# A change to a kernel

A Trainium2 kernel in raw Bass. Each change is traced through the code before it is run; then its result is given, and at the end why.

## The inputs

From the reference program:

~~~python
kernel_name = 'mk_gnn_ffn_d1_gnn_r8_6b59af'
~~~

The reference program's inputs, by name, type and shape:

~~~text
x: float32 [1250, 512]
src: int32 [20000]
dst: int32 [20000]
L0_gnn_Wq: float32 [512, 2048]
L0_gnn_bq: float32 [2048]
L0_gnn_Wk: float32 [512, 2048]
L0_gnn_bk: float32 [2048]
L0_gnn_Wv: float32 [512, 2048]
L0_gnn_bv: float32 [2048]
L0_gnn_Wskip: float32 [512, 2048]
L0_gnn_bskip: float32 [2048]
L0_gnn_Wlin: float32 [2048, 512]
L0_gnn_blin: float32 [512]
L0_gnn_gamma: float32 [512]
L0_gnn_beta: float32 [512]
L0_ffn_and_w1: float32 [160, 160]
L0_ffn_and_b1: float32 [160]
L0_ffn_and_w2: float32 [160, 160]
L0_ffn_and_b2: float32 [160]
L0_ffn_or_w1: float32 [160, 160]
L0_ffn_or_b1: float32 [160]
L0_ffn_or_w2: float32 [160, 160]
L0_ffn_or_b2: float32 [160]
L0_ffn_xor_w1: float32 [160, 160]
L0_ffn_xor_b1: float32 [160]
L0_ffn_xor_w2: float32 [160, 160]
L0_ffn_xor_b2: float32 [160]
~~~

## The kernel

This version passes the check below. Parts that the changes do not touch are left out, as marked.

~~~python
from contextlib import ExitStack
import numpy as np
import concourse.bass as bass
from concourse import mybir
F32 = mybir.dt.float32
F32R = mybir.dt.float32r
BF16 = mybir.dt.bfloat16
F16 = mybir.dt.float16
I32 = mybir.dt.int32
U16 = mybir.dt.uint16
U8 = mybir.dt.uint8
ALU = mybir.AluOpType
ACT = mybir.ActivationFunctionType
AX_X = mybir.AxisListType.X
N = 1250
E = 20000
D = 512
H = 4
P = 128
R = 125
NT = N // R
ET = E // R
KC = D // P
GT = 2
GC = GT * R
NG = NT // GT
RESULTS = 3
RING = 6
MARGIN = 2
SCALE = 1.0 / float(np.sqrt(D))
MASKED = 1.0e30
EPS = 1e-5
BANK = 512
HID = 160
FEAT = 6
ROUND = 12582912.0
LO_HI_OUT = 80
G_PROD, M_PROD, K_PROD = range(3)
LAST_G = 3 * (H - 1)
COLS = [(0, 512), (512, 512), (1024, N - 1024)]
PLANES = 3
NP = -(-N // PLANES)
PT_GROUPS = [(0, 4), (4, 4), (8, 2)]
def window(d):
    share = ET // NT
    return range(max(0, share * d - MARGIN), min(ET, share * (d + 1) + MARGIN))
def part(d, i):
    w = window(d)
    return w[len(w) * i // KC:len(w) * (i + 1) // KC]
def operands(p):
    h, kind = divmod(p, 3)
    return [5 * h + 2 * kind + i for i in range(2 if kind < K_PROD else 1)]
def graph_layer(nc, x, src, dst, weights, bias_cols, blin, gamma, beta, mlp_w1, mlp_w2, mlp_b2, out):
    mats = nc.dram_tensor("products", [2 * H, P, 2, KC, D], F32).ap()
    with ExitStack() as ctx:
        at = [(nc.sbuf_base + 63) // 64 * 64]
        sizes = {F32: 4, F32R: 4, I32: 4, BF16: 2, F16: 2, U16: 2}
        def put(name, shape, dt):
            t = nc.alloc_sbuf_tensor_at(name, shape, dt, offset=at[0])
            at[0] += (int(np.prod(shape[1:])) * sizes[dt] + 31) // 32 * 32
            return t
        def sem(name):
            return ctx.enter_context(nc.semaphore(name))
# ... lines 64 to 87 left out
        nib_id = put("nib_id", [P, 16], F32)
# ... lines 89 to 95 left out
        small = ones
# ... lines 97 to 125 left out
        tT = [put(f"tT{i}", [P, 2, KC, GC], F32R) for i in range(2)]
        pT = [put(f"pT{i}", [P, 2, NT, R], F32R) for i in range(2)]
        y = put("y", [P, 2, NT, D], F32R)
        maskb = put("maskb", [P, N], BF16)
        prob = [put(f"prob{i}", [P, N], F32) for i in range(2)]
        assert at[0] <= nc.sbuf_usable_end, at[0] - nc.sbuf_usable_end
        featT = put("featT", [FEAT, 2, R], F32)
        assert at[0] <= nc.sbuf_usable_end, at[0] - nc.sbuf_usable_end
        at[0] = arena
        gamma_bc = put("gamma_bc", [P, D], F32)
        beta_bc = put("beta_bc", [P, D], F32)
        w2_bc = put("w2_bc", [P, 3 * HID], F32)
        w1_sb = put("w1_sb", [FEAT, 3 * HID], F32)
        b2_bc = put("b2_bc", [P, 3], F32)
        xres = put("xres", [P, D], F32)
        xz = [put(f"xz{i}", [P, D], F32) for i in range(RESULTS)]
        assert at[0] <= arena + 2 * KC * D * 4, at[0] - arena
        ps_s = ctx.enter_context(nc.psum_tensor("ps_s", [P, 3 * BANK], F32))
        ps_t = ctx.enter_context(nc.psum_tensor("ps_t", [P, 2, BANK], F32))
        ps_o = ctx.enter_context(nc.psum_tensor("ps_o", [P, BANK], F32))
        ps_r = ctx.enter_context(nc.psum_tensor("ps_r", [P, 2, BANK], F32))
        wbank = [ps_t[:, 0, :], ps_t[:, 1, :], ps_o[:, :], ps_r[:, 0, :]]
        ps_brow = ps_r[0:4, 1, :]
# ... lines 149 to 154 left out
        x_in, edges_in, bias_in, tail_in = sem("x_in"), sem("edges_in"), sem("bias_in"), sem("tail_in")
# ... lines 156 to 160 left out
        prod_done, prod_hi, prod_free = sem("prod_done"), sem("prod_hi"), sem("prod_free")
        ksplit_ready = sem("ksplit_ready")
        uv_done, uv_saved, uvT_done, g0_ready = sem("uv_done"), sem("uv_saved"), sem("uvT_done"), sem("g0_ready")
        cd_rows_done, cd_rows_saved = sem("cd_rows_done"), sem("cd_rows_saved")
        onehot_ready, onehot_used, packed_ready, count_saved = (sem("onehot_ready"), sem("onehot_used"),
                                                                sem("packed_ready"), sem("count_saved"))
        ln_var, ln_rstd, xn_ready = sem("ln_var"), sem("ln_rstd"), sem("xn_ready")
        xt_done, xt_hi, xt_free = sem("xt_done"), sem("xt_hi"), sem("xt_free")
        dve_step = sem("dve_step")
        pool_step = sem("pool_step")
        bias_parts, u_ready, cd_done, cd_ready, total_done, total_ready = (
            sem("bias_parts"), sem("u_ready"), sem("cd_done"), sem("cd_ready"), sem("total_done"),
            sem("total_ready"))
# ... lines 174 to 185 left out
        tail_step = sem("tail_step")
        h_var, h_rstd, h_norm, h_res = sem("h_var"), sem("h_rstd"), sem("h_norm"), sem("h_res")
        z_var, z_rstd, z_norm = sem("z_var"), sem("z_rstd"), sem("z_norm")
        feat_ready, featT_ready, z_final, o_ready = (sem("feat_ready"), sem("featT_ready"), sem("z_final"),
                                                     sem("o_ready"))
        block = ctx.enter_context(nc.Block())
        def last_use(n):
            h, m = divmod(n, 5)
            return 3 * h + (0, 0, 1, 2, 2)[m]
        fill = {}
# ... lines 196 to 207 left out
        def side_fills(last, k):
            if k % 2 and k < NT - 1:
                return [(fill[last, "t", k] + half, k // 2 + 1, half) for half in range(2)]
            if not last and k in (NT, NT + 1):
                return [(8 + k, 0, k - NT)]
            return []
        def rot(h, local):
            return 2 + 20 * h + local
        @block.sync
        def _(sp):
            sp.dma_start(edge_i[0:R, 0, :], src).then_inc(edges_in, 16)
            sp.dma_start(edge_i[0:R, 1, :], dst).then_inc(edges_in, 16)
            for n in range(5 * H):
                if n >= 2:
                    sp.wait_ge(split_ready[n % 2], n // 2)
                sp.dma_start(stage[n % 2][:], weights[n % 5][n // 5]).then_inc(stage_in[n % 2], 16)
                if n == 1:
                    sp.dma_start(bcol[:], bias_cols).then_inc(bias_in, 16)
                    sp.dma_start(acc[0:R, :, :], x.rearrange("(t p) n -> p t n", p=R)).then_inc(x_in, 16)
                    sp.dma_start(srow_bc[0:R, :], blin.partition_broadcast(R)).then_inc(bias_in, 16)
            sp.wait_ge(prod_done, 12 * H)
            for i in range(KC):
                sp.wait_ge(prod_out[i], 32 * H)
            sp.dma_start(gbuf[:].bitcast(F32), mats[0]).then_inc(g_in, 16)
            sp.dma_start(mbuf[:].bitcast(F32), mats[1]).then_inc(m_in, 16)
            for h in range(H - 1):
                sp.wait_ge(rot_done, rot(h, 10))
                sp.dma_start(mbuf[:].bitcast(F32), mats[2 * h + 3]).then_inc(m_in, 16)
                sp.wait_ge(rot_done, rot(h, 18))
                sp.dma_start(gbuf[:].bitcast(F32), mats[2 * h + 2]).then_inc(g_in, 16)
            sp.wait_ge(rot_done, rot(H - 1, 10))
            sp.dma_start(gamma_bc[0:R, :], gamma.partition_broadcast(R)).then_inc(tail_in, 16)
            sp.dma_start(beta_bc[0:R, :], beta.partition_broadcast(R)).then_inc(tail_in, 16)
            sp.dma_start(w2_bc[0:R, :], mlp_w2.partition_broadcast(R)).then_inc(tail_in, 16)
            sp.dma_start(b2_bc[0:R, :], mlp_b2.partition_broadcast(R)).then_inc(tail_in, 16)
            sp.dma_start(w1_sb[:], mlp_w1).then_inc(tail_in, 16)
            for t in range(NT + 4):
                if t < NT:
                    if t >= 1:
                        sp.wait_ge(h_res, t)
                    sp.dma_start(xres[0:R, :], x[R * t:R * t + R, :]).then_inc(xres_in, 16)
                if t >= 4:
                    done = t - 4
                    sp.wait_ge(o_ready, done + 1)
                    sp.dma_start(out[R * done:R * done + R, :],
                                 xz[done % RESULTS][0:R, :]).then_inc(out_done[done % RESULTS], 16)
            for i in range(RESULTS):
                sp.wait_ge(out_done[i], 16 * len(range(i, NT, RESULTS)))
        @block.gpsimd
        def _(pool):
            nc.gpsimd.iota(node_id[0:R, :], [[1, N]], base=0, channel_multiplier=0,
                           allow_small_or_imprecise_dtypes=True).then_inc(ids_ready, 1)
            nc.gpsimd.memset(ones[:], 1.0).then_inc(pool_step, 1)
            nc.gpsimd.memset(ident[:], 0.0).then_inc(pool_step, 1)
            nc.gpsimd.memset(sel[:], 0.0).then_inc(pool_step, 1)
            nc.gpsimd.memset(eps_pow[:], -0.5).then_inc(pool_step, 1)
            nc.gpsimd.memset(big[:], MASKED).then_inc(pool_step, 1)
            nc.gpsimd.memset(bpad[:].bitcast(F32), 0.0).then_inc(pool_step, 1)
            pool.wait_ge(pool_step, 6)
            nc.gpsimd.affine_select(out=ident[:], in_=ident[:], compare_op=ALU.not_equal, fill=1.0, base=0,
                                    pattern=[[-1, P]], channel_multiplier=1).then_inc(consts_ready, 1)
            nc.gpsimd.iota(bits_w[0:R, :], [[0, 4], [-1, 16]], base=16, channel_multiplier=0,
                           allow_small_or_imprecise_dtypes=True).then_inc(consts_ready, 1)
            nc.gpsimd.iota(nib_id[0:R, :], [[1, 16]], base=int(ROUND), channel_multiplier=0,
                           allow_small_or_imprecise_dtypes=True).then_inc(consts_ready, 1)
            nc.gpsimd.affine_select(out=sel[:, 0, :], in_=sel[:, 0, :], compare_op=ALU.is_ge, fill=1.0,
                                    base=-2, pattern=[[0, R]], channel_multiplier=1).then_inc(consts_ready, 1)
            nc.gpsimd.affine_select(out=sel[:, 1, :], in_=sel[:, 1, :], compare_op=ALU.is_ge, fill=1.0,
                                    base=1, pattern=[[0, R]], channel_multiplier=-1).then_inc(consts_ready, 1)
            def store_product(p, i):
                pool.wait_ge(prod_free, 4 * p + i + 1)
                pool.dma_start(mats[2 * (p // 3) + p % 3, :, :, i],
                               prod_parts[:, :, i, :].bitcast(F32)).then_inc(prod_out[i], 16)
            def split_lo(p):
                for n in operands(p):
                    if n % 2:
                        pool.wait_ge(hi_ready[1], n // 2 + 1)
                        nc.gpsimd.tensor_tensor(opnd[n % 4][1][:], stage[1][:], opnd[n % 4][0][:].bitcast(F32),
                                                ALU.subtract).then_inc(split_ready[1], 1)
            steps = [6]
            def link(ins):
                steps[0] += 1
                ins.then_inc(pool_step, 1)
                pool.wait_ge(pool_step, steps[0])
            def factors(t, ready):
                link(nc.gpsimd.tensor_scalar(veps[0:R, t], mv[0:R, t, 1], EPS, None, ALU.add))
                link(nc.gpsimd.tensor_tensor(rstd[0:R, t], veps[0:R, t], eps_pow[0:R, t], ALU.pow))
                link(nc.gpsimd.tensor_tensor(nmr[0:R, t], mv[0:R, t, 0], rstd[0:R, t], ALU.mult))
                nc.gpsimd.tensor_scalar(nmr[0:R, t], nmr[0:R, t], -1.0, None, ALU.mult).then_inc(ready, 1)
            split_lo(0)
            for p in range(3 * H):
                for i in range(KC):
                    if p % 3 != K_PROD:
                        store_product(p, i)
                    if i == 0 and p + 1 < 3 * H:
                        split_lo(p + 1)
                if p == 0:
                    pool.wait_ge(ln_var, 1)
                    factors(slice(0, NT), ln_rstd)
            pool.wait_ge(tail_in, 80)
            for k in range(2, NT + 6):
                if k - 2 < NT:
                    t = k - 2
                    pool.wait_ge(h_var, t + 1)
                    factors(slice(t, t + 1), h_rstd)
                    pool.wait_ge(h_norm, t + 1)
                    a = acc[0:R, t, :]
                    link(nc.gpsimd.tensor_tensor(a, a, gamma_bc[0:R, :], ALU.mult))
                    link(nc.gpsimd.tensor_tensor(a, a, beta_bc[0:R, :], ALU.add))
                    pool.wait_ge(xres_in, 16 * (t + 1))
                    nc.gpsimd.tensor_tensor(a, a, xres[0:R, :], ALU.add).then_inc(h_res, 1)
                if 0 <= k - 3 < NT:
                    pool.wait_ge(z_var, k - 2)
                    factors(slice(k - 3, k - 2), z_rstd)
                if 0 <= k - 6 < NT:
                    t = k - 6
                    pool.wait_ge(z_final, t + 1)
                    nc.gpsimd.tensor_tensor(xz[t % RESULTS][0:R, :], xz[t % RESULTS][0:R, :], acc[0:R, t, :],
                                            ALU.add).then_inc(o_ready, 1)
        @block.scalar
        def _(act):
            def split_hi(p, odd):
                for n in operands(p):
                    if n % 2 == odd:
                        act.wait_ge(stage_in[odd], 16 * (n // 2 + 1))
                        if n >= 4:
                            act.wait_ge(prod_done, 4 * last_use(n - 4) + 4)
                        nc.scalar.activation(opnd[n % 4][0][:], stage[odd][:], ACT.Copy).then_inc(hi_ready[odd], 1)
            def save_counts(d):
                act.wait_ge(onehot_used, sum(len(window(t)) for t in range(d + 1)))
                if d:
                    act.wait_ge(count_saved, (PLANES + 1) * d)
                nc.scalar.activation(packed[0:R, 0:NP], ps_s[0:R, 0:NP], ACT.Copy).then_inc(packed_ready, 1)
                act.wait_ge(packed_ready, d + 1)
                planes = packed[0:R, 0:NP].bitcast(U8).rearrange("p (n b) -> p b n", b=4)
                for b in range(PLANES + 1):
                    to = count[0:R, d, NP * b:NP * b + NP] if b < PLANES else onehot_src[0][0:R, NP + 1:2 * NP + 1]
                    nc.scalar.activation(to, planes[:, b, :], ACT.Copy,
                                         accum_out=planesum[0:R, d, b:b + 1]).then_inc(count_saved, 1)
            act.wait_ge(consts_ready, 1)
            nc.scalar.activation(ident_r[:], ident[:], ACT.Copy).then_inc(consts_ready, 1)
            def save_product_hi(p, i):
                h, kind = divmod(p, 3)
                if kind == K_PROD:
                    if h == H - 1:
                        act.wait_ge(prod_free, 4 * p + i + 1)
                        act.wait_ge(prod_out[i], 32 * H)
                        nc.scalar.activation(prod[0][:, i, :], acc[:, i, :], ACT.Copy).then_inc(prod_hi, 1)
                    return
                act.wait_ge(prod_done, 4 * p + i + 1)
                if p:
                    act.wait_ge(prod_out[i], 16 * (2 * h + kind))
                nc.scalar.activation(prod[0][:, i, :], wbank[i], ACT.Copy).then_inc(prod_hi, 1)
# ... lines 361 to 382 left out
            def mask(n, d):
                nc.scalar.activation(maskb[0:R, :], count[0:R, d, 0:N], ACT.Relu, scale=-MASKED,
                                     bias=big[0:R, 0:1]).then_inc(mask_ready, 1)
            def rotating_hi(h, local, kind, a):
                r = rot(h, local)
                act.wait_ge(rot_done, r + 1)
                if kind == "y":
                    nc.scalar.activation(y[0:R, 0, a, :], ps_r[0:R, local % 2, :], ACT.Copy).then_inc(rot_hi, 1)
                    return
                g, half, head = a
                for j in range(2):
                    c = 2 * half + j
                    ins = nc.scalar.activation(tT[g % 2][:, 0, c, :], ps_r[:, local % 2, GC * j:GC * j + GC],
                                               ACT.Identity, bias=g0[:, head, c:c + 1])
                ins.then_inc(rot_hi, 1)
            def pt_high(h, d, groups):
                for j in groups:
                    a, w = PT_GROUPS[j]
                    m = 3 * (NT * h + d) + j
                    act.wait_ge(pt_done, m + 1)
                    nc.scalar.activation(pT[d % 2][0:R, 0, a:a + w, :],
                                         ps_t[0:R, (3 * d + j) % 2, 0:w * R].rearrange("p (k r) -> p k r", k=w),
                                         ACT.Copy).then_inc(pt_hi, 1)
            def tail(k):
                if 0 <= k - 2 < NT:
                    t = k - 2
                    act.wait_ge(h_rstd, t + 1)
                    normed(acc[0:R, t, :], t, h_norm)
            def tail_result(k):
                if 0 <= k - 4 < NT:
                    t = k - 4
                    act.wait_ge(z_rstd, t + 1)
                    if t >= RESULTS:
                        act.wait_ge(out_done[t % RESULTS], 16 * (t // RESULTS))
                    normed(xz[t % RESULTS][0:R, :], t, z_norm)
            def normed(dst, t, ready):
                nc.scalar.activation(dst, acc[0:R, t, :], ACT.Identity, scale=rstd[0:R, t:t + 1],
                                     bias=nmr[0:R, t:t + 1]).then_inc(ready, 1)
# ... lines 421 to 449 left out
        def _(dve):
            steps = [0]
            def link(ins):
                steps[0] += 1
                ins.then_inc(dve_step, 1)
                dve.wait_ge(dve_step, steps[0])
            def split_lo(p):
                for n in operands(p):
                    if n % 2 == 0:
                        dve.wait_ge(hi_ready[0], n // 2 + 1)
                        nc.vector.tensor_tensor(opnd[n % 4][1][:], stage[0][:], opnd[n % 4][0][:].bitcast(F32),
                                                ALU.subtract).then_inc(split_ready[0], 1)
            made = [0]
            def onehots(d, some):
                for t in some:
                    i = made[0]
                    if i >= RING:
                        dve.wait_ge(onehot_used, i - RING + 1)
                    nc.vector.tensor_scalar(onehot_src[i % RING][0:R, 0:NP], node_id[0:R, 0:NP],
                                            edge_p[0:R, 0, t:t + 1], edge_p[0:R, 1, t:t + 1],
                                            ALU.is_equal, ALU.mult)
                    nc.vector.tensor_scalar(onehot_dst[i % RING][0:R, :], node_id[0:R, R * d:R * d + R],
                                            edge_f[0:R, 1, t:t + 1], None, ALU.is_equal).then_inc(onehot_ready, 1)
                    made[0] += 1
            def skip_lo(i):
                dve.wait_ge(prod_hi, 8 * H + i + 1)
                nc.vector.tensor_tensor(prod[1][:, i, :], acc[:, i, :], prod[0][:, i, :].bitcast(F32),
                                        ALU.subtract).then_inc(ksplit_ready, 1)
# ... lines 478 to 525 left out
            for p in range(3 * H):
# ... lines 527 to 530 left out
                if p == LAST_G + 2:
# ... lines 532 to 537 left out
                    nc.vector.tensor_tensor(u_parts[:, :, 1, :], u_full[:], u_parts[:, :, 0, :].bitcast(F32),
                                            ALU.subtract).then_inc(g0_ready, 1)
                for i in range(KC):
                    if p + 1 < NT:
# ... lines 542 to 568 left out
                if p == 1:
                    for t in range(NT):
                        dve.wait_ge(xt_hi, t + 1)
                        nc.vector.tensor_tensor(xT[1][:, :, R * t:R * t + R],
                                                wbank[t % 4][:, 0:KC * R].rearrange("p (k r) -> p k r", k=KC),
                                                xT[0][:, :, R * t:R * t + R].bitcast(F32),
                                                ALU.subtract).then_inc(xt_free, 1)
            dve.wait_ge(cd_done, 1)
            link(nc.vector.tensor_copy(cconst[0:R, :], ps_cc))
# ... lines 578 to 590 left out
            with dve.If(missed > 0):
                for d in range(NT):
                    def rows_again(t):
                        nc.vector.tensor_scalar(onehot_src[0][0:R, :], node_id[0:R, :],
                                                edge_f[0:R, 0, bass.ds(t, 1)], None, ALU.is_equal)
                        nc.vector.tensor_scalar(onehot_dst[0][0:R, :], node_id[0:R, R * d:R * d + R],
                                                edge_f[0:R, 1, bass.ds(t, 1)], None,
                                                ALU.is_equal).then_inc(again_ready, 1)
                    rows_again(0)
                    with dve.Fori(1, ET) as t:
# ... lines 601 to 605 left out
                dve.wait_ge(again_saved, NT)
            nc.vector.tensor_scalar(has[0:R, :], rowsum[0:R, :], 0.0, None, ALU.is_gt).then_inc(count_final, 1)
            dve.wait_ge(bcast_done, 1)
            nc.vector.tensor_copy(vrow_bc[0:R, :], ps_bcast[0]).then_inc(bcast_saved, 1)
# ... lines 610 to 613 left out
            for t in range(NT):
                dve.wait_ge(skip_done, t + 1)
                bank = ps_o[0:R, :] if t % 2 == 0 else ps_r[0:R, 0, :]
                nc.vector.scalar_tensor_tensor(out=acc[0:R, t, :], in0=vrow_bc[0:R, :], scalar=has[0:R, t:t + 1],
                                               in1=bank, op0=ALU.mult, op1=ALU.add).then_inc(skip_free, 1)
                dve.wait_ge(skip_free, t + 1)
                nc.vector.tensor_tensor(acc[0:R, t, :], acc[0:R, t, :], srow_bc[0:R, :],
                                        ALU.add).then_inc(acc_ready, 1)
            def rotating_lo(h, local, kind, a):
                highs = local if kind == "y" or h < H - 1 else NT + 2 * (a[0] - 1) + a[1]
                dve.wait_ge(rot_hi, rot(h, highs) + 1)
                if kind == "y":
                    nc.vector.tensor_tensor(y[0:R, 1, a, :], ps_r[0:R, local % 2, :],
                                            y[0:R, 0, a, :].bitcast(F32), ALU.subtract).then_inc(rot_free, 1)
                    return
                g, half, head = a
                for j in range(2):
                    c = 2 * half + j
                    ins = nc.vector.scalar_tensor_tensor(
                        out=tT[g % 2][:, 1, c, :], in0=ps_r[:, local % 2, GC * j:GC * j + GC],
                        scalar=g0[:, head, c:c + 1], in1=tT[g % 2][:, 0, c, :].bitcast(F32),
                        op0=ALU.add, op1=ALU.subtract)
                ins.then_inc(rot_free, 1)
            def pt_low(h, d, groups):
                for j in groups:
                    a, w = PT_GROUPS[j]
                    m = 3 * (NT * h + d) + j
                    dve.wait_ge(pt_hi, m + 1)
                    nc.vector.tensor_tensor(pT[d % 2][0:R, 1, a:a + w, :],
                                            ps_t[0:R, (3 * d + j) % 2, 0:w * R].rearrange("p (k r) -> p k r", k=w),
                                            pT[d % 2][0:R, 0, a:a + w, :].bitcast(F32),
                                            ALU.subtract).then_inc(pt_free, 1)
            def add_out(h, d):
                n = NT * h + d
                dve.wait_ge(out_ps, n + 1)
                dve.wait_ge(zinv_ready, n + 1)
                nc.vector.scalar_tensor_tensor(out=acc[0:R, d, :], in0=ps_o[0:R, :], scalar=zinv[0:R, d:d + 1],
                                               in1=acc[0:R, d, :], op0=ALU.mult, op1=ALU.add).then_inc(acc_ready, 1)
            tails = [0]
            def chain(ins):
                tails[0] += 1
                ins.then_inc(tail_step, 1)
                dve.wait_ge(tail_step, tails[0])
            def moments(t, src, ready):
                chain(nc.vector.bn_stats(stats[0:R, t, :], src))
                nc.vector.bn_aggr(mv[0:R, t, :], stats[0:R, t, :]).then_inc(ready, 1)
            s_bits = small[0:R, 0:64]
            s_nib = small[0:R, 0:4]
            s_top = small[0:R, 64:68]
            s_feat = small[0:R, 68:80].rearrange("p (r f) -> p r f", r=2)
            s_flag = small[0:R, 80:83]
            s_w = small[0:R, 83:86]
            s_tmp = small[0:R, 83:85]
            s_act = small[0:R, 86:87]
            s_y = small[0:R, 87:93].rearrange("p (r o) -> p r o", r=2)
            s_sel = small[0:R, 93:95]
            hot = small[0:R, 95:127]
            s_one = hot.rearrange("p (r j) -> p r j", r=2)
            def features(t):
                z = xz[t % RESULTS]
                dve.wait_ge(z_norm, t + 1)
                chain(nc.vector.scalar_tensor_tensor(out=s_bits, in0=z[0:R, 16:80], scalar=0.5,
                                                     in1=bits_w[0:R, :], op0=ALU.is_gt, op1=ALU.mult))
                chain(nc.vector.tensor_reduce(s_top, s_bits.rearrange("p (g j) -> p g j", g=4), AX_X, ALU.max))
                chain(nc.vector.tensor_scalar(s_nib, s_top, -1.0, 16.0, ALU.mult, ALU.add))
                nib = s_nib.rearrange("p (v r) -> p r v", r=2)
                top4 = s_top.rearrange("p (v r) -> p r v", r=2)
                nc.vector.scalar_tensor_tensor(out=s_feat[:, :, 0:2], in0=top4, scalar=0.0, in1=nib,
                                               op0=ALU.is_gt, op1=ALU.mult)
                nc.vector.tensor_copy(s_feat[:, :, 2:4], z[0:R, 2:4].unsqueeze(1).broadcast_to([R, 2, 2]))
                nc.vector.tensor_copy(s_feat[:, :, 4:5], z[0:R, 1:2].unsqueeze(1).broadcast_to([R, 2, 1]))
                nc.vector.memset(s_feat[:, :, 5:6], 1.0).then_inc(feat_ready, 1)
            def feat_copy(t):
                local = fill[True, "feat", t]
                dve.wait_ge(rot_done, rot(H - 1, local) + 1)
                nc.vector.tensor_copy(featT[:], ps_r[0:FEAT, local % 2, 0:2 * R].rearrange(
                    "p (r n) -> p r n", r=2)).then_inc(rot_free, 1)
            def results(t):
                z = xz[t % RESULTS]
                local = fill[True, "hid", t]
                for r in range(2):
                    dve.wait_ge(rot_done, rot(H - 1, local + r) + 1)
                    hid = ps_r[0:R, (local + r) % 2, 0:3 * HID]
                    chain(nc.vector.scalar_tensor_tensor(out=hid, in0=hid, scalar=0.0, in1=w2_bc[0:R, :],
                                                         op0=ALU.max, op1=ALU.mult))
                    nc.vector.tensor_reduce(s_y[:, r, :], hid.rearrange("p (o k) -> p o k", o=3), AX_X,
                                            ALU.add).then_inc(rot_free, 1)
                dve.wait_ge(rot_free, rot(H - 1, local + 1) + 1)
                ins = nc.vector.tensor_tensor(s_y, s_y, b2_bc[0:R, :].unsqueeze(1).broadcast_to([R, 2, 3]),
                                              ALU.add)
                chain(ins)
                chain(nc.vector.tensor_scalar(s_flag, z[0:R, 1:4], 0.5, None, ALU.is_gt))
                chain(nc.vector.tensor_scalar(s_act, s_flag[:, 0:1], -1.0, 1.0, ALU.mult, ALU.add))
                nc.vector.tensor_copy(s_w[:, 0:1], s_flag[:, 0:1])
                chain(nc.vector.tensor_tensor(s_w[:, 1:2], s_act, s_flag[:, 1:2], ALU.mult))
                chain(nc.vector.tensor_tensor(s_w[:, 2:3], s_act, s_w[:, 1:2], ALU.subtract))
                chain(nc.vector.tensor_tensor(s_y, s_y, s_w.unsqueeze(1).broadcast_to([R, 2, 3]), ALU.mult))
                chain(nc.vector.tensor_reduce(s_sel, s_y, AX_X, ALU.add))
                chain(nc.vector.tensor_scalar(s_sel, s_sel, 0.0, 15.0, ALU.max, ALU.min))
                chain(nc.vector.tensor_scalar(s_tmp, s_sel, ROUND, None, ALU.add))
                chain(nc.vector.tensor_reduce(s_act, s_flag, AX_X, ALU.max))
                chain(nc.vector.tensor_scalar(s_sel[:, 0:1], z[0:R, 0:1], 0.5, 2.0, ALU.is_ge, ALU.mult))
                chain(nc.vector.tensor_tensor(s_act, s_act, s_sel[:, 0:1], ALU.mult))
                for r in range(2):
                    ins = nc.vector.tensor_scalar(s_one[:, r, :], nib_id[0:R, :], s_tmp[:, r:r + 1],
                                                  s_act, ALU.is_equal, ALU.mult)
                chain(ins)
                o = z[0:R, LO_HI_OUT:LO_HI_OUT + 32]
                nc.vector.tensor_tensor(o, o, hot, ALU.add).then_inc(z_final, 1)
            def tail(k):
                if 0 <= k - 2 < NT:
                    dve.wait_ge(acc_ready, NT * H + k - 1)
                    moments(k - 2, acc[0:R, k - 2, :], h_var)
                if 0 <= k - 3 < NT:
                    dve.wait_ge(h_res, k - 2)
                    moments(k - 3, acc[0:R, k - 3, :], z_var)
                if 0 <= k - 5 < NT:
                    feat_copy(k - 5)
            for half in range(2):
                rotating_lo(0, half - 2, "t", (0, half, 0))
            for h in range(H):
                last = h == H - 1
                for t in range(NT):
                    rotating_lo(h, t, "y", t)
                if last:
                    dve.wait_ge(tail_in, 80)
                for d in range(NT + 7 if last else NT + 2):
                    n = NT * h + d
                    if 0 <= d - 2 < NT:
                        pt_low(h, d - 2, [2])
                    if d < NT:
                        dve.wait_ge(scores_done, n + 1)
# ... lines 746 to 753 left out
                        nc.vector.tensor_scalar(nbias[0:R, d:d + 1], cd[0:R, d, h:h + 1], shift[0:R, d:d + 1],
                                                SCALE, ALU.subtract, ALU.mult).then_inc(nbias_ready, 1)
                    if last and 0 <= d - 5 < NT:
                        features(d - 5)
                    for local, g, half in side_fills(last, d):
                        rotating_lo(h, local, "t", (g, half, h if g else h + 1))
                    if d < NT:
# ... lines 761 to 765 left out
                        nc.vector.tensor_scalar(zcl[0:R, d:d + 1], zsum[0:R, d:d + 1], 1.0e-30, None,
                                                ALU.max).then_inc(zcl_ready, 1)
                        dve.wait_ge(zcl_ready, n + 1)
                        nc.vector.reciprocal(zinv[0:R, d:d + 1], zcl[0:R, d:d + 1]).then_inc(zinv_ready, 1)
# ... lines 770 to 778 left out
        def _(pe):
            def mm3(out_, a, b, start, stop):
                nc.tensor.matmul(out_, a[0], b[0], start=start, stop=False)
                nc.tensor.matmul(out_, a[0], b[1], start=False, stop=False)
                return nc.tensor.matmul(out_, a[1], b[0], start=False, stop=stop)
# ... lines 784 to 813 left out
            def uv_parts(h, wq, wk):
                if h == 0:
                    pe.wait_ge(bias_parts, 1)
                for a, (w, b) in enumerate(((wq, 1), (wk, 0))):
                    for k in range(KC):
                        at = 2 * H * (KC * h + k)
                        for s in range(2):
                            ins = nc.tensor.matmul(ps_uv[:, a, :], bpad[:, b, at:at + 2 * H], w[s][:, k, :],
                                                   start=(h == 0 and k == 0 and s == 0),
                                                   stop=(h == H - 1 and k == KC - 1 and s == 1))
                if h == H - 1:
                    ins.then_inc(uv_done, 1)
            def bias_rows(h, wlin):
                for k in range(KC):
                    w = bpart[:, KC * h + k, :]
                    nc.tensor.matmul(ps_brow, w, wlin[0][:, k, :], start=(h == 0 and k == 0), stop=False)
                    if h == 0:
                        nc.tensor.matmul(ps_brow[:, P * k:P * k + P], w, ident_r[:], start=False, stop=False)
                    ins = nc.tensor.matmul(ps_brow, w, wlin[1][:, k, :], start=False,
                                           stop=(h == H - 1 and k == KC - 1))
                if h == H - 1:
                    ins.then_inc(brow_done, 1)
            def cd_by_rows():
                pe.wait_ge(g0_ready, 1)
                for c, w in COLS:
                    for k in range(KC):
                        for s in range(2):
                            ins = nc.tensor.matmul(ps_s[0:2 * H, c:c + w],
                                                   u_parts[:, k, :, :].rearrange("p s h -> p (s h)"),
                                                   xT[s][:, k, c:c + w], start=(k == 0 and s == 0),
                                                   stop=(k == KC - 1 and s == 1))
                ins.then_inc(cd_rows_done, 1)
            used = [0]
            def count_part(d, i):
                if d and i == 0:
                    pe.wait_ge(packed_ready, d)
                for t in part(d, i):
                    n = used[0]
                    pe.wait_ge(onehot_ready, n + 1)
                    nc.tensor.matmul(ps_s[0:R, 0:NP], onehot_dst[n % RING][0:R, :], onehot_src[n % RING][0:R, 0:NP],
                                     start=(t == window(d)[0]),
                                     stop=(t == window(d)[-1])).then_inc(onehot_used, 1)
                    used[0] += 1
# ... lines 857 to 880 left out
            for t in range(NT):
                nc.tensor.transpose(ps_s[0:R, 2 * H * t:2 * H * t + 2 * H], cd_rows[:, R * t:R * t + R],
                                    ident[0:2 * H, 0:2 * H])
            nc.tensor.matmul(ps_cc, ones[:, 0:R], bsum[:], start=True, stop=True).then_inc(cd_done, 1)
            pe.wait_ge(count_saved, (PLANES + 1) * NT)
            nc.tensor.matmul(ps_total, ones[0:R, 0:1], planesum[0:R].rearrange("p t b -> p (t b)"), start=True,
                             stop=True).then_inc(total_done, 1)
            pe.wait_ge(brow_saved, 1)
            nc.tensor.matmul(ps_bcast[0], sel[:, 0, :], rows, start=True, stop=True)
            nc.tensor.matmul(ps_bcast[1], sel[:, 1, :], rows, start=True, stop=True).then_inc(bcast_done, 1)
            def skip_tile(t):
                if t >= 2:
                    pe.wait_ge(skip_free, t - 1)
                o = ps_o[0:R, :] if t % 2 == 0 else ps_r[0:R, 0, :]
                for k in range(KC):
                    ins = mm3(o, [xT[s][:, k, R * t:R * t + R] for s in range(2)], [prod[s][:, k, :] for s in range(2)],
                              k == 0, k == KC - 1)
                ins.then_inc(skip_done, 1)
# ... lines 899 to 909 left out
                    def step(t, start, stop):
                        pe.wait_ge(again_ready, ET * d + t + 1)
                        for c, w in COLS:
                            ins = nc.tensor.matmul(ps_s[0:R, c:c + w], onehot_dst[0][0:R, :],
                                                   onehot_src[0][0:R, c:c + w], start=start, stop=stop)
                        ins.then_inc(again_used, 1)
# ... lines 916 to 921 left out
            def score_side(h, local, half, g, ready):
                r = rot(h, local)
                if r >= 2:
                    pe.wait_ge(rot_free, r - 1)
                for j in range(2):
                    c = 2 * half + j
                    for k in range(KC):
                        ins = mm3(ps_r[:, local % 2, GC * j:GC * j + GC],
                                  [gbuf[:, s, k, P * c:P * c + P] for s in range(2)],
                                  [xT[s][:, k, GC * g:GC * g + GC] for s in range(2)], k == 0, k == KC - 1)
                ins.then_inc(rot_done, 1)
# ... lines 933 to 946 left out
            def t_fill(h, d):
                return fill[h == H - 1, "t", d - 1] if d else -2
            def transposes(h, d, groups):
                n = NT * h + d
                pe.wait_ge(prob_ready, n + 1)
                for j in groups:
                    a, w = PT_GROUPS[j]
                    pe.wait_ge(pt_free, 3 * n + (1 if j == 2 else 0))
                    for k in range(w):
                        ins = nc.tensor.transpose(ps_t[0:R, (3 * d + j) % 2, R * k:R * k + R],
                                                  prob[d % 2][0:R, R * (a + k):R * (a + k) + R], ident[0:R, 0:R])
                    ins.then_inc(pt_done, 1)
            def outputs(h, d):
                n = NT * h + d
                pe.wait_ge(pt_free, 3 * n + 2)
                pe.wait_ge(acc_ready, NT + n)
                if d == 0:
                    pe.wait_ge(rot_free, rot(h, NT))
                for t in range(NT):
                    if t == PT_GROUPS[2][0]:
                        pe.wait_ge(pt_free, 3 * n + 3)
                    ins = mm3(ps_o[0:R, :], [pT[d % 2][0:R, s, t, :] for s in range(2)],
                              [y[0:R, s, t, :] for s in range(2)], t == 0, t == NT - 1)
                ins.then_inc(out_ps, 1)
# ... lines 971 to 978 left out
            for h in range(H):
# ... lines 980 to 988 left out
                for d in range(NT + 7 if last else NT + 2):
# ... lines 990 to 1002 left out
                    if last and 0 <= d - 6 < NT:
                        t = d - 6
                        for r in range(2):
                            local = fill[True, "hid", t] + r
                            pe.wait_ge(rot_free, rot(h, local) - 1)
                            if r == 0:
                                pe.wait_ge(tail_in, 80)
                                pe.wait_ge(rot_free, rot(h, fill[True, "feat", t]) + 1)
                            nc.tensor.matmul(ps_r[0:R, local % 2, 0:3 * HID], featT[:, r, :], w1_sb[:],
                                             start=True, stop=True).then_inc(rot_done, 1)
                    if 2 <= d < NT + 2:
                        outputs(h, d - 2)
                    if 0 <= d - 1 < NT:
                        transposes(h, d - 1, [0, 1])
                    if last and 0 <= d - 5 < NT:
                        t = d - 5
                        local = fill[True, "feat", t]
                        pe.wait_ge(rot_free, rot(h, local) - 1)
                        pe.wait_ge(feat_ready, t + 1)
                        for r in range(2):
                            ins = nc.tensor.transpose(ps_r[0:FEAT, local % 2, R * r:R * r + R],
                                                      small[0:R, 68 + FEAT * r:68 + FEAT * r + FEAT],
                                                      ident[0:R, 0:R])
                        ins.then_inc(rot_done, 1)
_INS = ["x", "src", "dst", "Wq", "Wk", "Wv", "Wlin", "Wskip", "biases", "blin", "gamma", "beta", "mlp_w1",
        "mlp_w2", "mlp_b2"]
def kernel(**inputs):
    import concourse.bacc as _bacc
    from concourse.bass_utils import run_bass_kernel_spmd as _run
    def g(name):
        return np.ascontiguousarray(inputs[name])
    def rows_first(w):
        return np.ascontiguousarray(w.reshape(H, KC, P, D).transpose(0, 2, 1, 3))
# ... lines 1036 to 1058 left out
    ap = {n: nc.dram_tensor(f"in_{n}", a.shape, mybir.dt.from_np(a.dtype), kind="ExternalInput").ap()
          for n, a in arrays.items()}
    out = nc.dram_tensor("out_0", (N, D), F32, kind="ExternalOutput").ap()
# ... lines 1062 to 1066 left out
~~~

## The check

Each version is built for the chip and then run in the instruction-level simulator with its race detector on. The run must end, and the outputs must be finite and agree with the reference within bounds. A version can fail by a data race, a semaphore race, a deadlock, NaN or inf, wrong values, a read of memory that it has not written, or a refusal by the build. The simulator fills memory that was never written with NaN and refuses most reads of bytes that still belong to an earlier tile.

## Change 1, to the kernel above

~~~diff
--- before.py
+++ after.py
@@ -129,16 +129,19 @@
         maskb = put("maskb", [P, N], BF16)
         prob = [put(f"prob{i}", [P, N], F32) for i in range(2)]
         assert at[0] <= nc.sbuf_usable_end, at[0] - nc.sbuf_usable_end
-        featT = put("featT", [FEAT, 2, R], F32)
+        feat3 = put("feat3", [P, 2, 3 * FEAT], F32R)
+        featT = put("featT", [3 * FEAT, 2, R], F32R)
+        row_mask = put("row_mask", [3 * FEAT, 2], F32)
         assert at[0] <= nc.sbuf_usable_end, at[0] - nc.sbuf_usable_end
         at[0] = arena
         gamma_bc = put("gamma_bc", [P, D], F32)
         beta_bc = put("beta_bc", [P, D], F32)
         w2_bc = put("w2_bc", [P, 3 * HID], F32)
-        w1_sb = put("w1_sb", [FEAT, 3 * HID], F32)
+        w1_parts = put("w1_parts", [3 * FEAT, 3 * HID], F32R)
         b2_bc = put("b2_bc", [P, 3], F32)
         xres = put("xres", [P, D], F32)
         xz = [put(f"xz{i}", [P, D], F32) for i in range(RESULTS)]
+        w1_raw = xz[2][0:3 * FEAT, 0:3 * HID]
         assert at[0] <= arena + 2 * KC * D * 4, at[0] - arena
         ps_s = ctx.enter_context(nc.psum_tensor("ps_s", [P, 3 * BANK], F32))
         ps_t = ctx.enter_context(nc.psum_tensor("ps_t", [P, 2, BANK], F32))
@@ -164,6 +167,7 @@
         cd_rows_done, cd_rows_saved = sem("cd_rows_done"), sem("cd_rows_saved")
         onehot_ready, onehot_used, packed_ready, count_saved = (sem("onehot_ready"), sem("onehot_used"),
                                                                 sem("packed_ready"), sem("count_saved"))
+        rows_marked, w1_ready = sem("rows_marked"), sem("w1_ready")
         ln_var, ln_rstd, xn_ready = sem("ln_var"), sem("ln_rstd"), sem("xn_ready")
         xt_done, xt_hi, xt_free = sem("xt_done"), sem("xt_hi"), sem("xt_free")
         dve_step = sem("dve_step")
@@ -240,7 +244,8 @@
             sp.dma_start(beta_bc[0:R, :], beta.partition_broadcast(R)).then_inc(tail_in, 16)
             sp.dma_start(w2_bc[0:R, :], mlp_w2.partition_broadcast(R)).then_inc(tail_in, 16)
             sp.dma_start(b2_bc[0:R, :], mlp_b2.partition_broadcast(R)).then_inc(tail_in, 16)
-            sp.dma_start(w1_sb[:], mlp_w1).then_inc(tail_in, 16)
+            for i in range(3):
+                sp.dma_start(w1_raw[FEAT * i:FEAT * i + FEAT, :], mlp_w1).then_inc(tail_in, 16)
             for t in range(NT + 4):
                 if t < NT:
                     if t >= 1:
@@ -304,7 +309,13 @@
                 if p == 0:
                     pool.wait_ge(ln_var, 1)
                     factors(slice(0, NT), ln_rstd)
-            pool.wait_ge(tail_in, 80)
+            pool.wait_ge(tail_in, 7 * 16)
+            link(nc.gpsimd.memset(row_mask[:, 0:1], 1.0))
+            for base, way in ((-FEAT, 1), (2 * FEAT - 1, -1)):
+                link(nc.gpsimd.affine_select(out=row_mask[:, 0:1], in_=row_mask[:, 0:1], compare_op=ALU.is_ge,
+                                             fill=0.0, base=base, pattern=[[0, 1]], channel_multiplier=way))
+            nc.gpsimd.tensor_scalar(row_mask[:, 1:2], row_mask[:, 0:1], -1.0, 1.0, ALU.mult,
+                                    ALU.add).then_inc(rows_marked, 1)
             for k in range(2, NT + 6):
                 if k - 2 < NT:
                     t = k - 2
@@ -659,34 +670,58 @@
                 nc.vector.bn_aggr(mv[0:R, t, :], stats[0:R, t, :]).then_inc(ready, 1)
             s_bits = small[0:R, 0:64]
             s_nib = small[0:R, 0:4]
+            hot = small[0:R, 0:32]
+            s_one = hot.rearrange("p (r j) -> p r j", r=2)
             s_top = small[0:R, 64:68]
             s_feat = small[0:R, 68:80].rearrange("p (r f) -> p r f", r=2)
             s_flag = small[0:R, 80:83]
-            s_w = small[0:R, 83:86]
-            s_tmp = small[0:R, 83:85]
-            s_act = small[0:R, 86:87]
-            s_y = small[0:R, 87:93].rearrange("p (r o) -> p r o", r=2)
-            s_sel = small[0:R, 93:95]
-            hot = small[0:R, 95:127]
-            s_one = hot.rearrange("p (r j) -> p r j", r=2)
+            s_act = small[0:R, 83:84]
+            s_y = small[0:R, 84:90].rearrange("p (r o) -> p r o", r=2)
+            s_sel = small[0:R, 90:92]
+            s_w = [small[0:R, 92 + 3 * i:95 + 3 * i] for i in range(2)]
+            s_gate = [small[0:R, 98 + i:99 + i] for i in range(2)]
+            def split_w1():
+                dve.wait_ge(tail_in, 7 * 16)
+                dve.wait_ge(rows_marked, 1)
+                chain(nc.vector.tensor_copy(w1_parts[:], w1_raw))
+                chain(nc.vector.tensor_tensor(w1_raw, w1_raw, w1_parts[:].bitcast(F32), ALU.subtract))
+                chain(nc.vector.tensor_scalar(w1_parts[:], w1_parts[:].bitcast(F32), row_mask[:, 1:2], None, ALU.mult))
+                nc.vector.scalar_tensor_tensor(out=w1_parts[:], in0=w1_raw, scalar=row_mask[:, 0:1],
+                                               in1=w1_parts[:].bitcast(F32), op0=ALU.mult,
+                                               op1=ALU.add).then_inc(w1_ready, 1)
             def features(t):
                 z = xz[t % RESULTS]
                 dve.wait_ge(z_norm, t + 1)
                 chain(nc.vector.scalar_tensor_tensor(out=s_bits, in0=z[0:R, 16:80], scalar=0.5,
                                                      in1=bits_w[0:R, :], op0=ALU.is_gt, op1=ALU.mult))
                 chain(nc.vector.tensor_reduce(s_top, s_bits.rearrange("p (g j) -> p g j", g=4), AX_X, ALU.max))
+                nc.vector.tensor_copy(s_feat[:, :, 2:4], z[0:R, 2:4].unsqueeze(1).broadcast_to([R, 2, 2]))
                 chain(nc.vector.tensor_scalar(s_nib, s_top, -1.0, 16.0, ALU.mult, ALU.add))
                 nib = s_nib.rearrange("p (v r) -> p r v", r=2)
                 top4 = s_top.rearrange("p (v r) -> p r v", r=2)
                 nc.vector.scalar_tensor_tensor(out=s_feat[:, :, 0:2], in0=top4, scalar=0.0, in1=nib,
                                                op0=ALU.is_gt, op1=ALU.mult)
-                nc.vector.tensor_copy(s_feat[:, :, 2:4], z[0:R, 2:4].unsqueeze(1).broadcast_to([R, 2, 2]))
                 nc.vector.tensor_copy(s_feat[:, :, 4:5], z[0:R, 1:2].unsqueeze(1).broadcast_to([R, 2, 1]))
-                nc.vector.memset(s_feat[:, :, 5:6], 1.0).then_inc(feat_ready, 1)
+                chain(nc.vector.memset(s_feat[:, :, 5:6], 1.0))
+                for r in range(2):
+                    ins = nc.vector.tensor_copy(feat3[0:R, r, 0:2 * FEAT].rearrange("p (i f) -> p i f", i=2),
+                                                s_feat[:, r, :].unsqueeze(1).broadcast_to([R, 2, FEAT]))
+                chain(ins)
+                nc.vector.tensor_tensor(feat3[0:R, :, 2 * FEAT:], s_feat, feat3[0:R, :, 0:FEAT].bitcast(F32),
+                                        ALU.subtract).then_inc(feat_ready, 1)
+                w = s_w[t % 2]
+                chain(nc.vector.tensor_scalar(s_flag, z[0:R, 1:4], 0.5, None, ALU.is_gt))
+                chain(nc.vector.tensor_scalar(s_act, s_flag[:, 0:1], -1.0, 1.0, ALU.mult, ALU.add))
+                nc.vector.tensor_copy(w[:, 0:1], s_flag[:, 0:1])
+                chain(nc.vector.tensor_tensor(w[:, 1:2], s_act, s_flag[:, 1:2], ALU.mult))
+                chain(nc.vector.tensor_tensor(w[:, 2:3], s_act, w[:, 1:2], ALU.subtract))
+                nc.vector.tensor_scalar(s_gate[t % 2], z[0:R, 0:1], 0.5, 2.0, ALU.is_ge, ALU.mult)
+                chain(nc.vector.tensor_reduce(s_act, s_flag, AX_X, ALU.max))
+                chain(nc.vector.tensor_tensor(s_gate[t % 2], s_act, s_gate[t % 2], ALU.mult))
             def feat_copy(t):
                 local = fill[True, "feat", t]
                 dve.wait_ge(rot_done, rot(H - 1, local) + 1)
-                nc.vector.tensor_copy(featT[:], ps_r[0:FEAT, local % 2, 0:2 * R].rearrange(
+                nc.vector.tensor_copy(featT[:], ps_r[0:3 * FEAT, local % 2, 0:2 * R].rearrange(
                     "p (r n) -> p r n", r=2)).then_inc(rot_free, 1)
             def results(t):
                 z = xz[t % RESULTS]
@@ -699,24 +734,15 @@
                     nc.vector.tensor_reduce(s_y[:, r, :], hid.rearrange("p (o k) -> p o k", o=3), AX_X,
                                             ALU.add).then_inc(rot_free, 1)
                 dve.wait_ge(rot_free, rot(H - 1, local + 1) + 1)
-                ins = nc.vector.tensor_tensor(s_y, s_y, b2_bc[0:R, :].unsqueeze(1).broadcast_to([R, 2, 3]),
-                                              ALU.add)
-                chain(ins)
-                chain(nc.vector.tensor_scalar(s_flag, z[0:R, 1:4], 0.5, None, ALU.is_gt))
-                chain(nc.vector.tensor_scalar(s_act, s_flag[:, 0:1], -1.0, 1.0, ALU.mult, ALU.add))
-                nc.vector.tensor_copy(s_w[:, 0:1], s_flag[:, 0:1])
-                chain(nc.vector.tensor_tensor(s_w[:, 1:2], s_act, s_flag[:, 1:2], ALU.mult))
-                chain(nc.vector.tensor_tensor(s_w[:, 2:3], s_act, s_w[:, 1:2], ALU.subtract))
-                chain(nc.vector.tensor_tensor(s_y, s_y, s_w.unsqueeze(1).broadcast_to([R, 2, 3]), ALU.mult))
+                chain(nc.vector.tensor_tensor(s_y, s_y, b2_bc[0:R, :].unsqueeze(1).broadcast_to([R, 2, 3]),
+                                              ALU.add))
+                chain(nc.vector.tensor_tensor(s_y, s_y, s_w[t % 2].unsqueeze(1).broadcast_to([R, 2, 3]), ALU.mult))
                 chain(nc.vector.tensor_reduce(s_sel, s_y, AX_X, ALU.add))
                 chain(nc.vector.tensor_scalar(s_sel, s_sel, 0.0, 15.0, ALU.max, ALU.min))
-                chain(nc.vector.tensor_scalar(s_tmp, s_sel, ROUND, None, ALU.add))
-                chain(nc.vector.tensor_reduce(s_act, s_flag, AX_X, ALU.max))
-                chain(nc.vector.tensor_scalar(s_sel[:, 0:1], z[0:R, 0:1], 0.5, 2.0, ALU.is_ge, ALU.mult))
-                chain(nc.vector.tensor_tensor(s_act, s_act, s_sel[:, 0:1], ALU.mult))
+                chain(nc.vector.tensor_scalar(s_sel, s_sel, ROUND, None, ALU.add))
                 for r in range(2):
-                    ins = nc.vector.tensor_scalar(s_one[:, r, :], nib_id[0:R, :], s_tmp[:, r:r + 1],
-                                                  s_act, ALU.is_equal, ALU.mult)
+                    ins = nc.vector.tensor_scalar(s_one[:, r, :], nib_id[0:R, :], s_sel[:, r:r + 1],
+                                                  s_gate[t % 2], ALU.is_equal, ALU.mult)
                 chain(ins)
                 o = z[0:R, LO_HI_OUT:LO_HI_OUT + 32]
                 nc.vector.tensor_tensor(o, o, hot, ALU.add).then_inc(z_final, 1)
@@ -736,7 +762,7 @@
                 for t in range(NT):
                     rotating_lo(h, t, "y", t)
                 if last:
-                    dve.wait_ge(tail_in, 80)
+                    split_w1()
                 for d in range(NT + 7 if last else NT + 2):
                     n = NT * h + d
                     if 0 <= d - 2 < NT:
@@ -1006,9 +1032,9 @@
                             local = fill[True, "hid", t] + r
                             pe.wait_ge(rot_free, rot(h, local) - 1)
                             if r == 0:
-                                pe.wait_ge(tail_in, 80)
+                                pe.wait_ge(w1_ready, 1)
                                 pe.wait_ge(rot_free, rot(h, fill[True, "feat", t]) + 1)
-                            nc.tensor.matmul(ps_r[0:R, local % 2, 0:3 * HID], featT[:, r, :], w1_sb[:],
+                            nc.tensor.matmul(ps_r[0:R, local % 2, 0:3 * HID], featT[:, r, :], w1_parts[:],
                                              start=True, stop=True).then_inc(rot_done, 1)
                     if 2 <= d < NT + 2:
                         outputs(h, d - 2)
@@ -1020,8 +1046,8 @@
                         pe.wait_ge(rot_free, rot(h, local) - 1)
                         pe.wait_ge(feat_ready, t + 1)
                         for r in range(2):
-                            ins = nc.tensor.transpose(ps_r[0:FEAT, local % 2, R * r:R * r + R],
-                                                      small[0:R, 68 + FEAT * r:68 + FEAT * r + FEAT],
+                            ins = nc.tensor.transpose(ps_r[0:3 * FEAT, local % 2, R * r:R * r + R],
+                                                      feat3[0:R, r, :].bitcast(F32),
                                                       ident[0:R, 0:R])
                         ins.then_inc(rot_done, 1)
 _INS = ["x", "src", "dst", "Wq", "Wk", "Wv", "Wlin", "Wskip", "biases", "blin", "gamma", "beta", "mlp_w1",
~~~

### Trace

1. Hunks in order.
 - Allocation: `feat3` [128, 2, 18] F32R and `row_mask` [18, 2] F32 are new, and `featT` goes from 6 to 18 partitions and to F32R. In the arena `w1_parts` [18, 480] F32R replaces `w1_sb`, and `w1_raw` aliases `xz[2]`.
 - Semaphores `rows_marked` and `w1_ready` are added.
 - SP: three loads of `mlp_w1` into `w1_raw`, each on `tail_in`.
 - Pool: waits for 112, then builds `row_mask`.
 - DVE scratch: `hot` moves to columns 0:32 of `small`; `s_tmp` is gone; `s_w` and `s_gate` get two slots.
 - DVE code: `split_w1` is new, `features` makes `feat3`, the flags and the gate, and `results` shrinks.
 - PE: the hidden matmul takes `featT` and `w1_parts` after `w1_ready`; the transpose takes `feat3`.

2. Space. Arena bytes: 2048 + 2048 + 1920 + 1920 + 32 + 2048 + 3·2048 = 16160. The limit is 2·4·512·4 = 16384, so that assert holds; rows do not count per partition. Outside the arena, `feat3` takes 144 rounded to 160 and `row_mask` 32, while `featT` still takes 1000 rounded to 1024. Growth is 192 bytes. The earlier allocations are partly left out, so the full total cannot be formed.

3. `tail_in`. Four broadcasts and three weight loads give 7·16 = 112, which both `7 * 16` waits ask for. No 80 remains: Pool, DVE and PE are all changed. Each wait is for the full total, so partial DMA counts cannot satisfy it early. PE's lost `tail_in` wait is covered because `w1_ready` follows DVE's wait. DVE's reads of `w2_bc` and `b2_bc` come after `split_w1` in its order, and Pool has its own wait.

4. Can the new wait cycle? SP issues the loads after `rot(H - 1, 10)` = 72, that is, after y tile 9 of the last head. DVE reaches `split_w1` after freeing that same tile, exactly where its old wait stood. `rows_marked` needs only Pool's product stores, already past, and `tail_in`. Pool waits on no DVE tail result before it. No cycle.

5. Row mask. The memset gives 1. The first select keeps rows where -6 + p >= 0 and fills 0 elsewhere; the second keeps 11 - p >= 0. Keep-where-true agrees with `sel`, whose rows 0 and 1 get the fill 1 from base -2. Ones remain in rows 6 to 11, and column 1 is the complement. Each `link` waits for completion, so the in-place chain is ordered across the Q7 cores, and its count continues from `steps`. `rows_marked` fires on the last instruction.

6. Weight split. The first op writes the F32R rounding; the second leaves the residue in `w1_raw`; the third zeros rows 6:12 of `w1_parts`; the fourth adds residue·mask. Result: rows 0:6 high, 6:12 low, 12:18 high. The first three are chained, and the last reads only completed data. All DMA bytes are finite, so 0·residue is 0.

7. Is `xz[2]` overwritten by a result while the split still uses it? ACT first writes it at t = 2, after `act.wait_ge(z_rstd, t + 1)`. `z_rstd` comes from Pool after `z_var`, which DVE raises in `moments`, after `split_w1` and after chained operations. The aliased bytes are ordered. Before the split, the DMA's wait for 72 has released `mbuf`, the buffer the arena replaces, as for its neighbours.

8. Features, t = 0. `s_bits`, `s_top` and `s_nib` are chained; the copies to `s_feat` columns 2:4 and 4:5 precede the chained memset, so all of `s_feat` is complete before `feat3` is filled. Both `feat3` copies precede `chain(ins)`. The subtraction writes columns 12:18. Columns are therefore high, high, low. Against the weight rows the product is hi·hi + hi·lo + lo·hi, K = 18. Only lo·lo is dropped, as in `mm3`.

9. PE operands. The transpose reads [125, 18] as F32 with an F32 identity and writes PSUM partitions 0:18; columns 0:125 and 125:250 fit one bank. `feat_copy` writes F32R values already rounded, so the copy loses nothing. The matmul has both operands F32R, stationary [18, 125], moving [18, 480], out [125, 480], within 512 columns. DVE wrote both operands as F32R.

10. Is `feat3` refilled while PE reads it? `features(t + 1)` follows `feat_copy(t)`, which waits for `rot_done` of those transposes. That call order is partly unseen, but the old `s_feat` needed the same guard. `featT` is rewritten by `feat_copy(t + 1)`, after `results(t)` waited for both hidden matmuls.

11. Do two slots of `s_w` and `s_gate` suffice? The call of `results` is left out. PE's ring order is `feat(t)`, `hid(t)` twice, `feat(t+1)`: within an iteration the hidden matmuls for d - 6 precede the transposes for d - 5. DVE must free these banks in order, so `results(t)` precedes `feat_copy(t + 1)`. That in turn precedes `features(t + 2)` by step 10. So slot t%2 is read before it is reused.

12. Gate values. `s_flag`, `s_act`, `w[:, 1:2]` and `w[:, 2:3]` are chained in dependency order; the unchained `w[:, 0:1]` and first `s_gate` writes each have a later chained op before use. The formulas equal those removed. `z` columns 0:4 are untouched by the later add at 80:112, so computing them earlier changes nothing. Rounding in `s_sel` is in place and chained, and `nib_id` still starts at `ROUND`.

13. `hot` now shares 0:32 with `s_bits` and `s_nib`. In `results` the chained ops come between earlier reads of `s_nib` and the new writes. The reverse: the last add of `results` reads `hot` unchained, and a later `features` writes `s_bits`. For most t, a chained `moments` intervenes. Near the end, `results(7)` is followed by `feat_copy(8)` and then `features(9)`, perhaps with no completion wait. This is a write after a read on one in-order engine: the Trainium skill's VectorE page says the next op starts only after the pipe empties, and its measured staleness is for a read after a write. The add's own operand is complete because `chain(ins)` precedes it. How the detector judges this pair is not printed, so a small doubt stays.

14. Other scratch: `s_top` 64:68, `s_feat` 68:80, `s_flag` 80:83, `s_act` 83, `s_y` 84:90, `s_sel` 90:92, `s_w` 92:98, `s_gate` 98:100. They are disjoint and below the old end of 127.

15. Weighing. No certain fault appears. The riskiest access is `w1_raw` inside `xz[2]`, closed by `act.wait_ge(z_rstd, t + 1)`. The overlap of `hot` with `s_bits` and the unseen space total are what is left. A pass is the forecast.

Verdict before the run: it passes the check (chance of passing: 77 in 100).

### Result

The version failed with a data race.

~~~text
RaceCondition: Single-core race (core 0)
WRITE(ones_66) without proper synchronization with prior op READ(ones_66) which is DVE instruction #1450, but this WRITE is only synchronized with DVE instructions through #1449.
Prior Instruction I-4371 : DVE TensorTensor wait:S[tail_step]>=186 out=[dt.float32@xz1_140_set+80:[[512, 125], [1, 32]]] in=[dt.float32@xz1_140_set+80:[[512, 125], [1, 32]], dt.float32@ones_66_set:[[128, 125], [1, 32]]] op=AluOpType.add  update:S[z_final]++1
Current Instruction I-4375 : DVE TensorScalarPtr wait:S[z_norm]>=10 out=[dt.float32@ones_66_set:[[128, 125], [1, 64]]] in=[dt.float32@xz0_139_set+16:[[512, 125], [1, 64]], 0.5, dt.float32@bits_w_73_set:[[64, 125], [1, 64]]] op0=AluOpType.is_gt reverse0=False op1=AluOpType.mult reverse1=False apply_transpose=False is_tensor_scalar_addr=False is_scalar_tensor_tensor=True is_tensor_tensor_scan=False negate_second_output=False  update:S[tail_step]++1
~~~

## Trying a fix

Step 13 found this pair: I-4371 is the add of `results(7)` that reads `hot` in `ones_66`, and I-4375 the `s_bits` write of `features(9)`, `z_norm` >= 10. Moving `hot` to 0:32 set it off. DVE must wait for that add's own `z_final` count.

~~~diff
--- before.py
+++ after.py
@@ -747,4 +747,5 @@
                 o = z[0:R, LO_HI_OUT:LO_HI_OUT + 32]
                 nc.vector.tensor_tensor(o, o, hot, ALU.add).then_inc(z_final, 1)
+                dve.wait_ge(z_final, t + 1)
             def tail(k):
                 if 0 <= k - 2 < NT:
~~~

Each `results(t)` now ends only when its add has completed, so any later write to columns 0:64 is ordered after the read of `hot`. Only DVE raises `z_final`, once per tile in order, so t + 1 is always reached and no cycle arises. No space is added. The remaining risk is the numerical comparison or a later fault in the last tiles, which the race cut off. Chance of passing: 90 in 100.

The patched version passed the check.

The run confirms that this wait removes the reported pair and that no later failure was hidden; it was not run on a chip. The patch removes the reported race by completion of the reading add and keeps all of the change. It gives up a possible overlap: DVE now waits after each tile's add, also before work that never touches `hot`, and where a chained op already ordered the pair.

## Why change 1 failed

The check's rule decides: a write over bytes that an earlier DVE op reads needs a wait that reaches that read, or an explicit drain, even on one engine. Before the change `hot` was columns 95:127, apart from `s_bits` in 0:64, so no wait was needed. For earlier tiles a chained `moments` likely served, but the last ones belong to k = 12. Harm on a chip is not settled: the VectorE page's stale data is for a read after a write.

The trace in hindsight. Step 13 reached the exact pair, `results(7)` then `features(9)` "perhaps with no completion wait", and then let it go because "the next op starts only after the pipe empties". That was assumed to serve as ordering.

The same VectorE section says that the drain is not a data-visibility fence, and that a next op that is not held starts earlier. Here the operands start at partition 0 and no pointer scalar is involved, so the page's model gives no reason to hold the `s_bits` write.

The printed code pointed to the gap: the add increments `z_final`, and no printed DVE line of the failing version waits on it. The calls of `results`, `features`' neighbour in the loop, and of `tail` are in left-out lines, so the order of the two ops and the lack of a chained op between them are taken from the message. The kernel's own `chain` and `link` mark same-engine order by semaphore, which is what the patched version supplies.

Step 15 ranked `w1_raw` inside `xz[2]` as the riskiest access, although step 7 had ordered it by semaphores, and left the unordered overlap of `hot` with `s_bits` as a remainder.

To carry over. When scratch columns are re-packed so that two Vector operands newly overlap, find for each last reader the semaphore that the next writer waits on, and check the final iterations, where the chained ops that covered earlier trips have run out.
